# A change to a kernel

A Trainium2 kernel in raw Bass. Each change is traced through the code before it is run; then its result is given, and at the end why.

## The inputs

The reference program's inputs, by name, type and shape:

~~~text
x: float32 [128, 128, 128]
adj: float32 [128, 128]
L0_gnn_edge_bias: float32 [128, 128]
L0_gnn_gate_weight: float32 [128, 1]
L0_gnn_bias_gate: float32 [128, 1]
L0_gnn_out_edge_bias: float32 [128, 128]
L0_gnn_out_gate_weight: float32 [128, 1]
L0_gnn_out_bias_gate: float32 [128, 1]
L0_gnn_loop_gate: float32 [128, 1]
L1_gnn_Wg0: float32 [128, 128]
L1_gnn_bg0: float32 [128]
L1_gnn_Wg1: float32 [128, 128]
L1_gnn_bg1: float32 [128]
L1_gnn_Wih: float32 [4, 512, 128]
L1_gnn_Whh: float32 [4, 512, 128]
L1_gnn_bih: float32 [4, 512]
L1_gnn_bhh: float32 [4, 512]
L2_gnn_W1: float32 [256, 128]
L2_gnn_b1: float32 [256]
L2_gnn_g1: float32 [256]
L2_gnn_be1: float32 [256]
L2_gnn_W2: float32 [128, 256]
L2_gnn_b2: float32 [128]
L2_gnn_g2: float32 [128]
L2_gnn_be2: float32 [128]
L3_gnn_W: float32 [128, 384]
~~~

## The kernel

This version passes the check below. Parts that the changes do not touch are left out, as marked.

~~~python
from contextlib import ExitStack
# ... lines 2 to 7 stand in the diff
B, N, D = 128, 128, 128
GB = 4
S = 2
NIT = B // (GB * S)
NG = B // GB
C = GB * N
H1 = 2
NH, HD = 4, 32
EPS = 1e-5
MASKED = -3.0e38
MAXW = 4
GI, GF, GG, GO = range(4)
class Steps:
    def __init__(self, *names):
        self.at = {n: k + 1 for k, n in enumerate(names)}
        self.total = len(names)
    def done(self, it, name):
        return it * self.total + (self.total + self.at[name])
    def done_before(self, it, name):
        return it * self.total + self.at[name]
UNITS = [(1, 0, N, 0, GB // 2), (1, 0, N, GB // 2, GB // 2)]
UNITS += [(p, j, N // p, 0, GB) for p in range(2, MAXW + 1) for j in range(p)]
NU = len(UNITS)
PRE_PE = Steps("gates", "in", "out", "ax0", "xw0", "xw1", "ax1")
PRE_DVE = Steps("gates", "in", "out", "acc_in", "acc_out", "y", "stats", "aggr", "x1", "xw0", "xw1")
PRE_ACT = Steps("gates", "loop", "ax0", "h1", "h2")
PRE_POOL = Steps("veps", "rstd")
CELL_PE = Steps(*[f"{u}{x}" for u in range(NU) for x in ("ig", "fo")])
CELL_ACT = Steps(*[f"{u}{x}" for u in range(NU) for x in (("i", "g", "o", "t") if UNITS[u][1] == 0 else ("i", "g", "f", "o", "t"))])
CELL_DVE = Steps(*[f"{u}{x}" for u in range(NU) for x in (("c", "h") if UNITS[u][1] == 0 else ("ig", "fc", "c", "h"))])
POST_PE = Steps("hT", "agg", "w1a", "w1b")
POST_DVE = Steps("y", "stats", "aggr", "x2", "bna", "bnb")
POST_ACT = Steps("agg")
# ... lines 41 to 48 stand in the diff
    4: [("pre", 0, "out"), ("pre", 0, "acc_in"), ("keep", 0, "keep")],
    5: [("pre", 1, "out"), ("pre", 1, "acc_in"), ("keep", 1, "keep")],
    6: [("post", 0, "x2")], 7: [("post", 1, "x2")], 8: [("pre", 0, "y")], 9: [("post", 0, "agg"), ("pre", 1, "y")],
    10: [("post", 1, "agg"), ("pre", 0, "stats")], 11: [("pre", 1, "stats")],
    12: [("pre", 0, "x1")], 13: [("pre", 1, "x1")], 14: [("post", 0, "w1a"), ("pre", 0, "ax0")],
    15: [("post", 1, "w1a"), ("pre", 1, "ax0")], 16: [("pre", 0, "xw0")], 17: [("pre", 0, "h1"), ("pre", 1, "xw0")],
    18: [("post", 0, "w1b"), ("pre", 0, "xw1"), ("pre", 1, "h1")], 19: [("post", 1, "w1b"), ("pre", 1, "xw1")],
    20: [("pre", 0, "ax1")], 21: [("pre", 1, "ax1")],
}
SHIFT = {"pre": 1, "keep": 0, "post": -1}
IN_PE, IN_ACT = Steps("zt"), Steps("z")
IN_DVE, IN_POOL = Steps("y", "stats", "aggr", "x3"), Steps("veps", "rstd")
QKV_PE, QKV_ACT = Steps("x3t", "k", "q", "v"), Steps("x3t", "k", "q", "v")
ATT_PE = Steps("sc0", "sc1", "sc2", "pt0", "sc3", "pt1", "pv0", "pt2", "pv1", "pt3", "pv2", "pv3")
ATT_ACT = Steps("exp0", "exp1", "pt0", "exp2", "pt1", "exp3", "pt2", "pt3")
ATT_DVE = Steps("m0", "max0", "m1", "max1", "m2", "max2", "m3", "max3")
ATT_POOL = Steps("sub0", "sub1", "sub2", "sub3")
SAVE_ACT = Steps("x3k")
# ... lines 67 to 72 stand in the diff
    with eng.Fori(1, NIT - ahead) as it:
        body(it)
    for it in range(NIT - ahead, NIT + 1):
        body(it)
# ... lines 77 to 84 stand in the diff
            return ap.rearrange("p a b -> p (a b)")
        bank = [top.enter_context(nc.psum_tensor(f"bank{k}", [128, 512], F32)) for k in range(8)]
        tile = [b[:].rearrange("p (g c) -> p g c", g=GB) for b in bank]
        agg_all = sb("agg_all", [128, B, N])
        ident = sb("ident", [128, 128])
        minus_half = sb("minus_half", [128, GB])
        w1T = sb("w1T", [128, H1 * 128])
        w2T = sb("w2T", [128, H1, 128])
        w3 = sb("w3", [128, 3 * D])
        mask = sb("mask", [128, 128])
        bn1_stats = sb("bn1_stats", [128, H1, NG, 6])
        bn2_stats = sb("bn2_stats", [128, NG, 6])
        bn1_par = sb("bn1_par", [128, 3, H1])
        bn2_par = sb("bn2_par", [128, 3])
        carrier = sem("carrier")
        adj_in, consts_in, weights_in = sem("adj_in"), sem("consts_in"), sem("weights_in")
        def settle(eng):
            eng.sem_inc(carrier, 1)
        with ExitStack() as one:
            def sb1(name, shape):
                return sb(name, shape, one)
            adj, adjT = sb1("adj", [128, 128]), sb1("adjT", [128, 128])
            w_inT, w_outT = sb1("w_inT", [128, 128]), sb1("w_outT", [128, 128])
            a_hatT = sb1("a_hatT", [128, 128])
# ... lines 109 to 117 left out
            x_f = [sb1(f"x_f{s}", [128, GB, N]) for s in range(S)]
# ... lines 119 to 123 left out
            hT = [sb1(f"hT{s}", [128, GB, N]) for s in range(S)]
            seq = [sb1(f"seq{s}", [128, GB, N]) for s in range(S)]
# ... lines 126 to 130 left out
            agg = [sb1(f"agg{s}", [128, GB, N]) for s in range(S)]
# ... lines 132 to 137 left out
            with ExitStack() as zero:
                pool_set, dve_set, dve_link, pe_set = (sem(n, zero) for n in ("pool_set", "dve_set", "dve_link", "pe_set"))
                tmp, tmp2, origin, an = (sb(n, [128, 128], zero) for n in ("tmp", "tmp2", "origin", "an"))
                with nc.Block() as block:
# ... lines 142 to 148 left out
                    def _(sp):
                        for dst, src in adj_loads:
                            sp.dma_start(dst[:], src).then_inc(adj_in, 16)
                        for dst, src in loads:
                            sp.dma_start(dst[:], src).then_inc(consts_in, 16)
                        sp.dma_start(gate_b[:, 0:2], t["gate_b"]).then_inc(consts_in, 16)
                    @block.gpsimd
                    def _(pool):
# ... lines 157 to 165 left out
                    def _(dve):
# ... lines 167 to 186 left out
                        nc.vector.tensor_tensor(deg[:, 5:6], deg[:, 1:2], deg[:, 2:3], ALU.subtract).then_inc(dve_link, 1)
# ... lines 188 to 199 left out
                    def _(pe):
# ... lines 201 to 204 left out
            x_in = [sem(f"x_in{s}", one) for s in range(S)]
            x2_out = [sem(f"x2_out{s}", one) for s in range(S)]
            agg_out = [sem(f"agg_out{s}", one) for s in range(S)]
            pre_pe, pre_act, pre_dve, pre_pool, keep_pool, cell_pe, cell_act, cell_dve, post_pe, post_act, post_dve, post_pool = (
                [sem(f"{n}{s}", one) for s in range(S)]
# ... lines 210 to 215 left out
            weight_loads = [(wihT, t["wihT"]), (whhT, t["whhT"]), (w1T, t["w1T"]), (w2T, t["w2T"]), (w3, t["w3"])]
            def group(it, s):
                return bass.ds(it * (S * GB) + s * GB, GB)
            def body_of(unit, piece):
                def body(it):
                    def fill(k):
                        for stage, s, name in FILL[k]:
                            if exists(it + SHIFT[stage]):
                                piece(stage, it + SHIFT[stage], s, name)
                    for u in range(NU):
                        for s in range(S):
                            k = S * u + s
                            if exists(it):
                                unit(it, s, u, lambda k=k: fill(k))
                            else:
                                fill(k)
                return body
            with nc.Block() as block:
                @block.sync
                def _(sp):
                    for s in range(S):
                        sp.sem_inc(x2_out[s], 16)
                        sp.sem_inc(agg_out[s], 16)
                    def body(it):
                        if exists(it - 1):
                            for s in range(S):
                                sp.wait_ge(post_dve[s], POST_DVE.done(it - 1, "x2"))
                                settle(sp)
                                sp.dma_start(x2_dram[:, group(it - 1, s), :], x2[s][:]).then_inc(x2_out[s], 16)
                                sp.wait_ge(post_act[s], POST_ACT.done(it - 1, "agg"))
                                settle(sp)
                                sp.dma_start(agg_all[:, group(it - 1, s), :], agg[s][:]).then_inc(agg_out[s], 16)
                        if exists(it + 2):
                            for s in range(S):
                                sp.wait_ge(pre_dve[s], PRE_DVE.done_before(it + 2, "y"))
                                settle(sp)
                                sp.wait_ge(pre_pe[s], PRE_PE.done_before(it + 2, "gates"))
                                settle(sp)
                                sp.dma_start(x_t[s][:], t["x_t"][:, group(it + 2, s), :]).then_inc(x_in[s], 16)
                                sp.dma_start(x_f[s][:], t["x_f"][:, group(it + 2, s), :]).then_inc(x_in[s], 16)
                    body(-2)
                    for dst, src in weight_loads:
                        sp.dma_start(dst[:], src).then_inc(weights_in, 16)
# ... lines 259 to 264 left out
                    for s in range(S):
                        sp.wait_ge(agg_out[s], 16 * NIT + 16)
                        sp.wait_ge(x2_out[s], 16 * NIT + 16)
                @block.tensor
                def _(pe):
                    for s in range(S):
                        pe.sem_inc(pre_pe[s], PRE_PE.total)
                        pe.sem_inc(cell_pe[s], CELL_PE.total)
                        pe.sem_inc(post_pe[s], POST_PE.total)
# ... lines 274 to 280 left out
                    def pre(it, s, name):
                        if name == "gates":
                            pe.wait_ge(pre_act[s], PRE_ACT.done_before(it, "h2"))
# ... lines 284 to 287 left out
                        elif name == "in":
                            pe.wait_ge(pre_dve[s], PRE_DVE.done(it, "gates"))
                            pe.matmul(PB[s][:], w_inT[:], flat(x_t[s][:]), start=True, stop=True).then_inc(pre_pe[s], 1)
                        elif name == "out":
                            pe.wait_ge(pre_dve[s], PRE_DVE.done(it, "in"))
                            pe.matmul(PB[s][:], w_outT[:], flat(x_t[s][:]), start=True, stop=True).then_inc(pre_pe[s], 1)
# ... lines 294 to 296 left out
                        elif name == "xw0":
                            pe.wait_ge(pre_act[s], PRE_ACT.done(it, "ax0"))
                            pe.matmul(PB[s][:], wg0[:], flat(axT[s][:]), start=True, stop=True).then_inc(pre_pe[s], 1)
                        elif name == "xw1":
                            pe.wait_ge(pre_act[s], PRE_ACT.done(it, "h1"))
# ... lines 302 to 305 left out
                    def cell(it, s, u, inside):
# ... lines 307 to 320 left out
                        if u == 0:
                            pe.wait_ge(pre_act[s], PRE_ACT.done(it, "h2"))
                            pe.wait_ge(cell_act[s], CELL_ACT.done_before(it, f"{NU - 1}o"))
# ... lines 324 to 341 left out
                    def post(it, s, name):
                        if name == "hT":
                            pe.wait_ge(cell_dve[s], CELL_DVE.done(it, f"{NU - 1}h"))
                            pe.wait_ge(post_dve[s], POST_DVE.done_before(it, "bnb"))
# ... lines 346 to 349 left out
                        elif name == "w1a":
                            pe.wait_ge(post_act[s], POST_ACT.done(it, "agg"))
                            pe.matmul(QB[s][:], w1T[:, 0:128], flat(agg[s][:]), start=True, stop=True).then_inc(post_pe[s], 1)
                        elif name == "w1b":
                            pe.wait_ge(post_dve[s], POST_DVE.done(it, "bna"))
                            pe.matmul(QB[s][:], w1T[:, 128:256], flat(agg[s][:]), start=True, stop=True).then_inc(post_pe[s], 1)
                    def piece(stage, it, s, name):
                        if stage != "keep":
                            (pre if stage == "pre" else post)(it, s, name)
                    body = body_of(cell, piece)
# ... lines 360 to 363 left out
                def _(act):
                    for s in range(S):
                        act.sem_inc(pre_act[s], PRE_ACT.total)
                        act.sem_inc(cell_act[s], CELL_ACT.total)
                        act.sem_inc(post_act[s], POST_ACT.total)
                    def piece(stage, it, s, name):
                        if name == "gates":
                            act.wait_ge(pre_dve[s], PRE_DVE.done(it, "gates"))
                            act.activation(sg[s][:], gz[s][:], ACT.Sigmoid).then_inc(pre_act[s], 1)
                        elif name == "in":
                            act.wait_ge(pre_act[s], PRE_ACT.done(it, "gates"))
                            for b in range(GB):
                                last = act.activation(y1[s][:, b, :], x_t[s][:, b, :], ACT.Copy, scale=sg[s][:, b, 2:3])
                            last.then_inc(pre_act[s], 1)
                        elif name == "ax0":
                            act.wait_ge(pre_pe[s], PRE_PE.done(it, "ax0"))
                            act.activation(axT[s][:], PT[s], ACT.Copy).then_inc(pre_act[s], 1)
                        elif name == "h1":
                            act.wait_ge(pre_dve[s], PRE_DVE.done(it, "xw0"))
                            act.activation(h1T[s][:], xw[s][:], ACT.Relu).then_inc(pre_act[s], 1)
                        elif name == "ax1":
                            act.wait_ge(pre_pe[s], PRE_PE.done(it, "ax1"))
                            act.activation(hT[s][:], PT[s], ACT.Relu).then_inc(pre_act[s], 1)
                        elif name == "agg":
                            act.wait_ge(agg_out[s], it * 16 + 16)
                            act.wait_ge(post_pe[s], POST_PE.done(it, "agg"))
                            act.activation(agg[s][:], QT[s], ACT.Copy).then_inc(post_act[s], 1)
                    def cell(it, s, u, inside):
                        p, j, nw, b0, nb = UNITS[u]
                        n = nw * nb
                        def gate(dst, g, func):
                            k, at = {GI: (0, 0), GG: (0, 256), GF: (1, 0), GO: (1, 256)}[g]
                            col = 4 * (p - 1) + g
                            act.activation(dst[s][:, 0:n], GATE[s][k][:, at:at + n], func,
                                           bias=b_cell[:, col:col + 1]).then_inc(cell_act[s], 1)
# ... lines 399 to 406 left out
                        if u == 0:
                            act.wait_ge(cell_dve[s], CELL_DVE.done_before(it, f"{NU - 1}h"))
# ... lines 409 to 412 left out
                    over(act, body_of(cell, piece))
                @block.vector
                def _(dve):
                    for s in range(S):
                        dve.sem_inc(pre_dve[s], PRE_DVE.total)
                        dve.sem_inc(cell_dve[s], CELL_DVE.total)
                        dve.sem_inc(post_dve[s], POST_DVE.total)
                    def pre(it, s, name):
                        def own(step):
                            dve.wait_ge(pre_dve[s], PRE_DVE.done(it, step))
                        def wide(m):
                            return m[:].unsqueeze(1).broadcast_to([128, GB, m.shape[-1]])
# ... lines 425 to 449 left out
                        elif name == "stats":
                            own("y")
                            settle(dve)
                            for b in range(GB):
                                last = dve.bn_stats(ln_s[s][:, b, :], y1[s][:, b, :])
                            last.then_inc(pre_dve[s], 1)
                            own("stats")
                            settle(dve)
# ... lines 458 to 460 left out
                        elif name == "x1":
                            dve.wait_ge(keep_pool[s], KEEP.done_before(it, "keep"))
                            dve.wait_ge(pre_pool[s], PRE_POOL.done(it, "rstd"))
                            settle(dve)
                            for b in range(GB):
                                last = dve.tensor_scalar(x1[s][:, b, :], y1[s][:, b, :], ln_mv[s][:, b, 0:1],
                                                         ln_r[s][:, b:b + 1], ALU.subtract, ALU.mult)
# ... lines 468 to 471 left out
                    def cell(it, s, u, inside):
# ... lines 473 to 483 left out
                        if u == 0:
                            dve.wait_ge(post_pe[s], POST_PE.done_before(it, "hT"))
                        dve.wait_ge(cell_act[s], CELL_ACT.done(it, f"{u}t"))
                        if j == p - 1:
                            o = seq[s][:, b0:b0 + nb, bass.ds(j, nw, p)] if p > 1 else seq[s][:, b0:b0 + nb, :]
# ... lines 489 to 492 left out
                    def post(it, s, name):
                        def own(step):
                            dve.wait_ge(post_dve[s], POST_DVE.done(it, step))
                            settle(dve)
# ... lines 497 to 500 left out
                        elif name == "stats":
                            own("y")
                            for b in range(GB):
                                last = dve.bn_stats(post_s[s][:, b, :], y2[s][:, b, :])
                            last.then_inc(post_dve[s], 1)
                            own("stats")
# ... lines 507 to 509 left out
                        elif name == "x2":
                            dve.wait_ge(x2_out[s], it * 16 + 16)
                            dve.wait_ge(post_pool[s], POST_POOL.done(it, "rstd"))
                            settle(dve)
                            for b in range(GB):
                                last = dve.tensor_scalar(x2[s][:, b, :], y2[s][:, b, :], post_mv[s][:, b, 0:1],
                                                         post_r[s][:, b:b + 1], ALU.subtract, ALU.mult)
                            last.then_inc(post_dve[s], 1)
                        elif name in ("w1a", "w1b"):
                            dve.wait_ge(post_pe[s], POST_PE.done(it, name))
                            settle(dve)
                            stats = bn1_stats[:, int(name == "w1b"), bass.ds(it * S + s, 1), :]
                            dve.bn_stats(stats.rearrange("p a b -> p (a b)"), QB[s][:]).then_inc(post_dve[s], 1)
                    def piece(stage, it, s, name):
                        if stage != "keep":
                            (pre if stage == "pre" else post)(it, s, name)
                    over(dve, body_of(cell, piece))
                @block.gpsimd
                def _(pool):
                    for s in range(S):
                        pool.sem_inc(pre_pool[s], PRE_POOL.total)
                        pool.sem_inc(keep_pool[s], KEEP.total)
                        pool.sem_inc(post_pool[s], POST_POOL.total)
                    def rstd(r, mv, done, steps, it):
                        settle(pool)
# ... lines 535 to 537 left out
                    def piece(stage, it, s, name):
                        if stage == "pre" and name == "stats":
                            pool.wait_ge(pre_dve[s], PRE_DVE.done(it, "aggr"))
                            rstd(ln_r[s], ln_mv[s], pre_pool[s], PRE_POOL, it)
                        elif name == "stats":
                            pool.wait_ge(post_dve[s], POST_DVE.done(it, "aggr"))
                            rstd(post_r[s], post_mv[s], post_pool[s], POST_POOL, it)
                        elif name == "keep":
                            pool.wait_ge(post_dve[s], POST_DVE.done_before(it, "y"))
                            settle(pool)
                            pool.wait_ge(pre_dve[s], PRE_DVE.done(it, "x1"))
                            settle(pool)
                            pool.tensor_copy(x1k[s][:], x1[s][:]).then_inc(keep_pool[s], 1)
                    over(pool, body_of(lambda it, s, u, inside: inside(), piece))
        bn1_mv = sb("bn1_mv", [128, H1, 2])
        bn1_scale, bn1_shift = sb("bn1_scale", [128, H1]), sb("bn1_shift", [128, H1])
        bn2_mv = sb("bn2_mv", [128, 2])
        bn2_scale, bn2_shift = sb("bn2_scale", [128, 1]), sb("bn2_shift", [128, 1])
        bn_tmp = sb("bn_tmp", [128, 2 * H1])
        def bn_dve(dve, s_dve, s_pool, n, stats, mv, b, g, be, scale, shift):
            count = [0]
            def step(ins):
                ins.then_inc(s_dve, 1)
                count[0] += 1
                dve.wait_ge(s_dve, count[0])
            for k in range(n):
                step(dve.bn_aggr(mv[k], stats[k]))
            mean_ap = bn_mean(mv, n)
            step(dve.tensor_tensor(bn_tmp[:, 0:n], mean_ap, b, ALU.add))
            step(dve.tensor_tensor(bn_tmp[:, n:2 * n], b, bn_tmp[:, 0:n], ALU.subtract))
            dve.wait_ge(s_pool, 2)
            step(dve.tensor_tensor(scale, scale, g, ALU.mult))
            step(dve.tensor_tensor(bn_tmp[:, 0:n], bn_tmp[:, n:2 * n], scale, ALU.mult))
            step(dve.tensor_tensor(shift, bn_tmp[:, 0:n], be, ALU.add))
            return count[0]
        def bn_mean(mv, n):
            return bn1_mv[:, :, 0] if n == H1 else bn2_mv[:, 0:1]
        def bn_pool(pool, s_dve, s_pool, n, var, scale):
            pool.wait_ge(s_dve, n)
            pool.tensor_scalar(scale, var, EPS, None, ALU.add).then_inc(s_pool, 1)
            pool.wait_ge(s_pool, 1)
# ... lines 579 to 644 stand in the diff
            bn2_dve, bn2_pool = sem("bn2_dve", three), sem("bn2_pool", three)
            fixed_set = sem("fixed_set", three)
            x2_in, out_done = ([sem(f"{n}{s}", three) for s in range(S)] for n in ("x2_in", "out_done"))
            in_pe, in_act, in_dve, in_pool, qkv_pe, qkv_act, att_pe, att_act, att_dve, att_pool, save_act, out_dve, out_pool, out_act = (
                [sem(f"{n}{s}", three) for s in range(S)]
                for n in ("in_pe", "in_act", "in_dve", "in_pool", "qkv_pe", "qkv_act", "att_pe", "att_act", "att_dve",
                          "att_pool", "save_act", "out_dve", "out_pool", "out_act"))
            x2b = [sb3(f"x2b{s}", [128, GB, D]) for s in range(S)]
            z, ya, yc, x3, x3k, x3T, qT, fin = ([sb3(f"{n}{s}", [128, GB, D]) for s in range(S)]
                                                    for n in ("z", "ya", "yc", "x3_", "x3k", "x3T", "qT", "fin"))
            kH = [sb3(f"kH{s}", [128, GB, NH, N]) for s in range(S)]
            v = [sb3(f"v{s}", [128, GB, NH, HD + 1]) for s in range(S)]
            pr = [[sb3(f"pr{s}{b}", [128, NH, N]) for b in range(GB)] for s in range(S)]
            prT = [sb3(f"prT{k}", [128, NH, N]) for k in range(2)]
            mx = [sb3(f"mx{s}", [128, GB, NH]) for s in range(S)]
            rec = [sb3(f"rec{s}", [128, GB, NH]) for s in range(S)]
            in_s, out_s = ([sb3(f"{n}{s}", [128, GB, 6]) for s in range(S)] for n in ("in_s", "out_s"))
            in_mv, out_mv = ([sb3(f"{n}{s}", [128, GB, 2]) for s in range(S)] for n in ("in_mv", "out_mv"))
            in_r, out_r, out_mr, out_sh = ([sb3(f"{n}{s}", [128, GB]) for s in range(S)]
                                           for n in ("in_r", "out_r", "out_mr", "out_sh"))
            PTB = [tile[0], tile[1]]
            OB = [bank[6 + k][:, 0:2 * NH * (HD + 1)].rearrange("p (b h e) -> p b h e", b=2, h=NH) for k in range(2)]
            SB, ST = bank[2:6], tile[2:6]
            X3T_T, K_B, Q_B, V_B, Z_T = 3, 0, 1, 1, 2
            BN2_DONE = 1 + 5
# ... lines 670 to 687 stand in the diff
            with nc.Block() as block:
                @block.sync
                def _(sp):
                    for s in range(S):
                        sp.sem_inc(out_done[s], 16)
                    def load(it, s):
                        sp.wait_ge(in_dve[s], IN_DVE.done_before(it, "y"))
                        settle(sp)
                        sp.dma_start(x2b[s][:], x2_dram[:, group3(it, s), :]).then_inc(x2_in[s], 16)
                    def store(it, s):
                        sp.wait_ge(out_act[s], OUT_ACT.done(it, "out"))
                        settle(sp)
                        sp.dma_start(out[:, group3(it, s), :], fin[s][:]).then_inc(out_done[s], 16)
                    def body(it):
                        for s in range(S):
                            each(it, s, 4, load)
                            each(it, s, -2, store)
                    over(sp, body, 2)
                    for s in range(S):
                        sp.wait_ge(out_done[s], 16 * NIT + 16)
                @block.gpsimd
                def _(pool):
                    for sems, steps in ((in_pool, IN_POOL), (att_pool, ATT_POOL), (out_pool, OUT_POOL)):
                        for s in range(S):
                            pool.sem_inc(sems[s], steps.total)
# ... lines 713 to 716 left out
                    def rstd(r, mv, done, steps, it):
                        settle(pool)
# ... lines 719 to 721 left out
                    def sub(it, s, b):
                        pool.wait_ge(att_dve[s], ATT_DVE.done(it, f"max{b}"))
                        pool.tensor_tensor(pr[s][b][:], pr[s][b][:], mx[s][:, b, :].unsqueeze(2).broadcast_to([128, NH, N]),
                                           ALU.subtract).then_inc(att_pool[s], 1)
# ... lines 726 to 732 left out
                    def last_norm(it, s):
                        pool.wait_ge(out_act[s], OUT_ACT.done_before(it, "out"))
# ... lines 735 to 739 left out
                        settle(pool)
                        pool.tensor_scalar(out_sh[s][:], out_mr[s][:], -1.0, None, ALU.mult).then_inc(out_pool[s], 1)
                    def slot(it, s, b):
                        if b == 3:
                            each(it, s, -1, residual)
                        each(it, s, 0, sub, b)
                        if b == 0:
                            each(it, s, 2, in_norm)
                        if b == 1:
                            each(it, s, -2, last_norm)
                    over(pool, halves(slot), 2)
                @block.tensor
                def _(pe):
                    for sems, steps in ((in_pe, IN_PE), (qkv_pe, QKV_PE), (att_pe, ATT_PE)):
                        for s in range(S):
                            pe.sem_inc(sems[s], steps.total)
                    def turn_tile(dst, src):
                        for b in range(GB):
                            last = pe.transpose(dst[:, b, :], src[:, b, :], ident[:])
                        return last
                    def other(it, s, sems, steps, name):
                        if s:
                            pe.wait_ge(sems[0], steps.done(it, name))
                        else:
                            pe.wait_ge(sems[1], steps.done_before(it, name))
                    def zt(it, s):
                        other(it, s, in_dve, IN_DVE, "y")
                        if not isinstance(it, int) or S * it + s >= 3:
                            jt, js = shift(it, s, -3)
                            pe.wait_ge(att_dve[js], ATT_DVE.done(jt, "m2"))
                        pe.wait_ge(in_act[s], IN_ACT.done(it, "z"))
                        turn_tile(ST[Z_T], z[s]).then_inc(in_pe[s], 1)
                    def x3t(it, s):
                        pe.wait_ge(att_dve[s], ATT_DVE.done_before(it, "m3"))
# ... lines 774 to 776 left out
                    def k(it, s):
                        other(it, s, att_dve, ATT_DVE, "m0")
                        pe.wait_ge(qkv_act[s], QKV_ACT.done(it, "x3t"))
                        pe.matmul(SB[K_B][:], w3[:, D:2 * D], flat(x3T[s][:]), start=True, stop=True).then_inc(qkv_pe[s], 1)
                    def q(it, s):
                        other(it, s, att_dve, ATT_DVE, "m1")
                        pe.matmul(SB[Q_B][:], w3[:, 0:D], flat(x3T[s][:]), start=True, stop=True).then_inc(qkv_pe[s], 1)
# ... lines 784 to 788 left out
                    def scores(it, s, b):
# ... lines 790 to 793 left out
                        if b == 2 and exists(it + 1):
                            pe.wait_ge(in_dve[s], IN_DVE.done(it + 1, "y"))
                        if b == 3:
                            jt, js = shift(it, s, 1)
                            if exists(jt):
                                pe.wait_ge(qkv_act[js], QKV_ACT.done(jt, "x3t"))
                            else:
                                other(it, s, att_dve, ATT_DVE, "m3")
                        pe.matmul(SB[b][:], qT[s][:, b, :], flat(kH[s][:, b]), start=True, stop=True).then_inc(att_pe[s], 1)
# ... lines 803 to 816 left out
                    def slot(it, s, b):
                        if b == 0:
                            each(it, s, 0, scores, 0)
                        if b == 3:
                            each(it, s, 3, zt)
                        each(it, s, 1, (x3t, k, q, vee)[b])
                        graph(it, s, b, 2, turn)
                        if b < 3:
                            each(it, s, 0, scores, b + 1)
                        graph(it, s, b, 3, values)
                    pe.wait_ge(fixed_set, 2 * S)
                    over(pe, halves(slot), 2)
                @block.scalar
                def _(act):
                    for sems, steps in ((in_act, IN_ACT), (qkv_act, QKV_ACT), (att_act, ATT_ACT), (save_act, SAVE_ACT),
                                        (out_act, OUT_ACT)):
                        for s in range(S):
                            act.sem_inc(sems[s], steps.total)
                    act.wait_ge(bn2_dve, BN2_DONE)
                    act.wait_ge(fixed_set, 2 * S)
                    def norm(dst, src, r, sh):
                        for b in range(GB):
                            last = act.activation(dst[:, b, :], src[:, b, :], ACT.Identity, bias=sh[:, b:b + 1],
                                                  scale=r[:, b:b + 1])
                        return last
                    def batch_norm(it, s):
                        act.wait_ge(in_pe[s], IN_PE.done_before(it, "zt"))
                        settle(act)
                        act.activation(z[s][:], agg_all[:, group3(it, s), :], ACT.Identity, bias=bn2_shift[:, 0:1],
                                       scale=bn2_scale[:, 0:1]).then_inc(in_act[s], 1)
                    def keep(it, s):
                        act.wait_ge(out_pool[s], OUT_POOL.done_before(it, "y"))
                        act.wait_ge(in_dve[s], IN_DVE.done(it, "x3"))
                        act.activation(x3k[s][:], x3[s][:], ACT.Copy).then_inc(save_act[s], 1)
                    def copy(it, s, name, dst, src):
                        act.wait_ge(qkv_pe[s], QKV_PE.done(it, name))
                        act.activation(dst, src, ACT.Copy).then_inc(qkv_act[s], 1)
                    def x3t(it, s):
                        copy(it, s, "x3t", x3T[s][:], ST[X3T_T])
                    def k(it, s):
                        act.wait_ge(qkv_pe[s], QKV_PE.done(it, "k"))
                        for h in range(NH):
                            rows = slice(h * HD, (h + 1) * HD)
                            last = act.activation(kH[s][rows, :, h, :], ST[K_B][rows], ACT.Copy)
# ... lines 861 to 868 left out
                    def turned(it, s, b):
                        act.wait_ge(att_pe[s], ATT_PE.done(it, f"pt{b}"))
                        act.activation(prT[b % 2][:], PTB[b % 2], ACT.Copy).then_inc(att_act[s], 1)
                    def last_norm(it, s):
                        act.wait_ge(out_pool[s], OUT_POOL.done(it, "shift"))
# ... lines 874 to 887 left out
                def _(dve):
                    for sems, steps in ((in_dve, IN_DVE), (att_dve, ATT_DVE), (out_dve, OUT_DVE)):
                        for s in range(S):
                            dve.sem_inc(sems[s], steps.total)
# ... lines 892 to 894 left out
                    def norm_stats(it, y, st, mv, done, steps):
# ... lines 896 to 899 left out
                        dve.wait_ge(done, steps.done(it, "stats"))
# ... lines 901 to 911 left out
                    def in_norm(it, s):
                        dve.wait_ge(save_act[s], SAVE_ACT.done_before(it, "x3k"))
                        dve.wait_ge(qkv_pe[s], QKV_PE.done_before(it, "x3t"))
# ... lines 915 to 926 left out
                    def over_sums(it, s):
# ... lines 928 to 933 left out
                        dve.wait_ge(out_act[s], OUT_ACT.done_before(it, "out"))
# ... lines 935 to 983 left out
~~~

## The check

Each version is built for the chip and then run in the instruction-level simulator with its race detector on. The run must end, and the outputs must be finite and agree with the reference within bounds. A version can fail by a data race, a semaphore race, a deadlock, NaN or inf, wrong values, a read of memory that it has not written, or a refusal by the build. The simulator fills memory that was never written with NaN and refuses most reads of bytes that still belong to an earlier tile.

## Change 1, to the kernel above

~~~diff
--- before.py
+++ after.py
@@ -2,6 +2,7 @@
 import concourse.bass as bass
 from concourse import mybir
 F32 = mybir.dt.float32
+F32R = mybir.dt.float32r
 ALU = mybir.AluOpType
 ACT = mybir.ActivationFunctionType
 AX = mybir.AxisListType.X
@@ -41,8 +42,10 @@
 POST_POOL = Steps("veps", "rstd")
 KEEP = Steps("keep")
 MLP_PE = Steps("w1a", "w1b", "w2")
-MLP_ACT = Steps("h0", "h1", "out")
-MLP_DVE = Steps("bn")
+MLP_ACT = Steps("h0", "h1", "hi1", "out")
+MLP_DVE = Steps("hi0", "lo0", "bn")
+MLP_POOL = Steps("lo1")
+CUT = Steps("agg")
 FILL = {
     0: [("post", 0, "hT"), ("pre", 0, "gates")], 1: [("post", 1, "hT"), ("pre", 1, "gates")],
     2: [("pre", 0, "in"), ("post", 0, "stats")], 3: [("pre", 1, "in"), ("post", 1, "stats")],
@@ -67,6 +70,12 @@
 OUT_DVE, OUT_POOL, OUT_ACT = Steps("rec", "att", "stats", "aggr"), Steps("y", "veps", "rstd", "mr", "shift"), Steps("out")
 def exists(it):
     return not isinstance(it, int) or 0 <= it < NIT
+def shift(it, s, n):
+    return it + (s + n) // S, (s + n) % S
+def each(it, s, n, piece, *args):
+    jt, js = shift(it, s, n)
+    if exists(jt):
+        piece(jt, js, *args)
 def over(eng, body, ahead=1, first=None):
     for it in range(-ahead if first is None else first, 1):
         body(it)
@@ -77,8 +86,15 @@
 def build(nc, t, out):
     x2_dram = nc.dram_tensor("x2_dram", (N, B, D), F32, kind="Internal").ap()
     with ExitStack() as top:
-        def sb(name, shape, ctx=top):
-            return ctx.enter_context(nc.sbuf_tensor(name, shape, F32))
+        def sb(name, shape, ctx=top, dtype=F32):
+            return ctx.enter_context(nc.sbuf_tensor(name, shape, dtype))
+        def parts(name, shape, ctx=top):
+            return [sb(f"{name}_{k}", shape, ctx, F32R) for k in ("hi", "lo")]
+        def split_matmul(pe, dst, weights, moving, start=True, stop=True):
+            (w_hi, w_lo), (m_hi, m_lo) = weights, moving
+            pe.matmul(dst, w_hi, m_hi, start=start, stop=False)
+            pe.matmul(dst, w_lo, m_hi, start=False, stop=False)
+            return pe.matmul(dst, w_hi, m_lo, start=False, stop=stop)
         def sem(name, ctx=top):
             return ctx.enter_context(nc.semaphore(name))
         def flat(ap):
@@ -579,66 +595,133 @@
             pool.tensor_tensor(scale, scale, minus_half[:, 0:n], ALU.pow).then_inc(s_pool, 1)
         with ExitStack() as two:
             bn1_dve, bn1_pool = sem("bn1_dve", two), sem("bn1_pool", two)
-            mlp_pe, mlp_act, mlp_dve = ([sem(f"{n}{s}", two) for s in range(S)] for n in ("mlp_pe", "mlp_act", "mlp_dve"))
+            w_hi_done, w_lo_done = sem("w_hi_done", two), sem("w_lo_done", two)
+            mlp_pe, mlp_act, mlp_dve, mlp_pool, cut_dve, cut_pool = (
+                [sem(f"{n}{s}", two) for s in range(S)]
+                for n in ("mlp_pe", "mlp_act", "mlp_dve", "mlp_pool", "cut_dve", "cut_pool"))
+            w1s, w2s = parts("w1s", [128, H1 * 128], two), parts("w2s", [128, H1, 128], two)
+            aggs = [parts(f"aggs{s}", [128, GB, N], two) for s in range(S)]
             hid1 = [sb(f"hid1_{s}", [128, H1, C], two) for s in range(S)]
+            hids = [parts(f"hids{s}", [128, H1, C], two) for s in range(S)]
             BN1_DONE = H1 + 5
             W1B = [[bank[0], bank[1]], [bank[2], bank[3]]]
             W2B = [bank[4], bank[5]]
+            def cols(it, s):
+                return agg_all[:, bass.ds(it * (S * GB) + s * GB, GB), :]
+            def whole(hi):
+                return hi.bitcast(F32)
+            def groups(group):
+                def body(it):
+                    for s in range(S):
+                        group(it, s)
+                return body
             with nc.Block() as block:
-                def cols(it, s):
-                    return agg_all[:, bass.ds(it * (S * GB) + s * GB, GB), :]
                 @block.gpsimd
                 def _(pool):
+                    for s in range(S):
+                        pool.sem_inc(mlp_pool[s], MLP_POOL.total)
+                        pool.sem_inc(cut_pool[s], CUT.total)
+                    for k, (w, (hi, lo)) in enumerate(((w1T, w1s), (w2T, w2s))):
+                        pool.wait_ge(w_hi_done, k + 1)
+                        pool.tensor_tensor(lo[:], w[:], whole(hi[:]), ALU.subtract).then_inc(w_lo_done, 1)
+                    def agg_lo(it, s):
+                        pool.wait_ge(cut_dve[s], CUT.done(it, "agg"))
+                        settle(pool)
+                        pool.tensor_tensor(aggs[s][1][:], cols(it, s), whole(aggs[s][0][:]), ALU.subtract).then_inc(cut_pool[s], 1)
+                    def lo1(it, s):
+                        pool.wait_ge(mlp_act[s], MLP_ACT.done(it, "hi1"))
+                        pool.tensor_tensor(hids[s][1][:, 1, :], hid1[s][:, 1, :], whole(hids[s][0][:, 1, :]),
+                                           ALU.subtract).then_inc(mlp_pool[s], 1)
+                    def group(it, s):
+                        each(it, s, 2, agg_lo)
+                        each(it, s, 0, lo1)
+                    body = groups(group)
+                    body(-1)
                     bn_pool(pool, bn1_dve, bn1_pool, H1, bn1_mv[:, :, 1], bn1_scale[:])
+                    over(pool, body, first=0)
                 @block.tensor
                 def _(pe):
                     for s in range(S):
                         pe.sem_inc(mlp_pe[s], MLP_PE.total)
-                    with pe.Fori(0, NIT) as it:
-                        for s in range(S):
-                            for h in range(H1):
-                                pe.wait_ge(mlp_act[s], MLP_ACT.done_before(it, f"h{h}"))
-                                settle(pe)
-                                pe.matmul(W1B[s][h][:], w1T[:, h * 128:(h + 1) * 128], cols(it, s), start=True,
-                                          stop=True).then_inc(mlp_pe[s], 1)
-                        for s in range(S):
-                            pe.wait_ge(mlp_act[s], MLP_ACT.done_before(it, "out"))
-                            pe.wait_ge(mlp_dve[s], MLP_DVE.done_before(it, "bn"))
-                            for h in range(H1):
-                                pe.wait_ge(mlp_act[s], MLP_ACT.done(it, f"h{h}"))
-                                last = pe.matmul(W2B[s][:], w2T[:, h, :], hid1[s][:, h, :], start=(h == 0),
-                                                 stop=(h == H1 - 1))
-                            last.then_inc(mlp_pe[s], 1)
+                    pe.wait_ge(w_lo_done, 2)
+                    def first(it, s):
+                        for h in range(H1):
+                            pe.wait_ge(mlp_act[s], MLP_ACT.done_before(it, f"h{h}"))
+                            pe.wait_ge(cut_pool[s], CUT.done(it, "agg"))
+                            split_matmul(pe, W1B[s][h][:], [w[:, h * 128:(h + 1) * 128] for w in w1s],
+                                         [flat(a[:]) for a in aggs[s]]).then_inc(mlp_pe[s], 1)
+                    def second(it, s):
+                        pe.wait_ge(mlp_act[s], MLP_ACT.done_before(it, "out"))
+                        pe.wait_ge(mlp_dve[s], MLP_DVE.done_before(it, "bn"))
+                        pe.wait_ge(mlp_dve[s], MLP_DVE.done(it, "lo0"))
+                        split_matmul(pe, W2B[s][:], [w[:, 0, :] for w in w2s], [h[:, 0, :] for h in hids[s]], stop=False)
+                        pe.wait_ge(mlp_pool[s], MLP_POOL.done(it, "lo1"))
+                        split_matmul(pe, W2B[s][:], [w[:, 1, :] for w in w2s], [h[:, 1, :] for h in hids[s]],
+                                     start=False).then_inc(mlp_pe[s], 1)
+                    def group(it, s):
+                        each(it, s, -1, second)
+                        each(it, s, 1, first)
+                    over(pe, groups(group))
                 @block.scalar
                 def _(act):
                     for s in range(S):
                         act.sem_inc(mlp_act[s], MLP_ACT.total)
+                    for w, (hi, lo) in ((w1T, w1s), (w2T, w2s)):
+                        act.activation(hi[:], w[:], ACT.Copy).then_inc(w_hi_done, 1)
                     act.wait_ge(bn1_dve, BN1_DONE)
-                    with act.Fori(0, NIT) as it:
-                        for s in range(S):
-                            for h, name in enumerate(("w1a", "w1b")):
-                                act.wait_ge(mlp_pe[s], MLP_PE.done(it, name))
-                                act.activation(hid1[s][:, h, :], W1B[s][h][:], ACT.Relu, bias=bn1_shift[:, h:h + 1],
-                                               scale=bn1_scale[:, h:h + 1]).then_inc(mlp_act[s], 1)
-                        for s in range(S):
-                            act.wait_ge(mlp_dve[s], MLP_DVE.done(it, "bn"))
-                            settle(act)
-                            act.activation(cols(it, s), W2B[s][:].rearrange("p (b n) -> p b n", b=GB),
-                                           ACT.Copy).then_inc(mlp_act[s], 1)
+                    def hidden(it, s):
+                        for h, name in enumerate(("w1a", "w1b")):
+                            if h:
+                                act.wait_ge(mlp_pool[s], MLP_POOL.done_before(it, "lo1"))
+                            else:
+                                act.wait_ge(mlp_dve[s], MLP_DVE.done_before(it, "lo0"))
+                            act.wait_ge(mlp_pe[s], MLP_PE.done(it, name))
+                            act.activation(hid1[s][:, h, :], W1B[s][h][:], ACT.Relu, bias=bn1_shift[:, h:h + 1],
+                                           scale=bn1_scale[:, h:h + 1]).then_inc(mlp_act[s], 1)
+                        act.wait_ge(mlp_pe[s], MLP_PE.done_before(it, "w2"))
+                        act.wait_ge(mlp_act[s], MLP_ACT.done(it, "h1"))
+                        act.activation(hids[s][0][:, 1, :], hid1[s][:, 1, :], ACT.Copy).then_inc(mlp_act[s], 1)
+                    def output(it, s):
+                        act.wait_ge(mlp_dve[s], MLP_DVE.done(it, "bn"))
+                        settle(act)
+                        act.activation(cols(it, s), W2B[s][:].rearrange("p (b n) -> p b n", b=GB),
+                                       ACT.Copy).then_inc(mlp_act[s], 1)
+                    def group(it, s):
+                        each(it, s, -2, output)
+                        each(it, s, 0, hidden)
+                    over(act, groups(group))
                 @block.vector
                 def _(dve):
                     for s in range(S):
                         dve.sem_inc(mlp_dve[s], MLP_DVE.total)
+                        dve.sem_inc(cut_dve[s], CUT.total)
+                    def agg_hi(it, s):
+                        dve.wait_ge(mlp_pe[s], MLP_PE.done_before(it, "w1b"))
+                        settle(dve)
+                        dve.tensor_copy(aggs[s][0][:], cols(it, s)).then_inc(cut_dve[s], 1)
+                    def half0(it, s):
+                        dve.wait_ge(mlp_act[s], MLP_ACT.done(it, "h0"))
+                        dve.wait_ge(mlp_pe[s], MLP_PE.done_before(it, "w2"))
+                        dve.tensor_copy(hids[s][0][:, 0, :], hid1[s][:, 0, :]).then_inc(mlp_dve[s], 1)
+                        dve.wait_ge(mlp_dve[s], MLP_DVE.done(it, "hi0"))
+                        dve.tensor_tensor(hids[s][1][:, 0, :], hid1[s][:, 0, :], whole(hids[s][0][:, 0, :]),
+                                          ALU.subtract).then_inc(mlp_dve[s], 1)
+                    def stats(it, s):
+                        dve.wait_ge(mlp_pe[s], MLP_PE.done(it, "w2"))
+                        settle(dve)
+                        dve.bn_stats(bn2_stats[:, bass.ds(it * S + s, 1), :].rearrange("p a b -> p (a b)"),
+                                     W2B[s][:]).then_inc(mlp_dve[s], 1)
+                    def group(it, s):
+                        each(it, s, -2, stats)
+                        each(it, s, 2, agg_hi)
+                        each(it, s, 0, half0)
+                    body = groups(group)
+                    body(-1)
                     n = bn_dve(dve, bn1_dve, bn1_pool, H1, [bn1_stats[:, h, :, :].rearrange("p a b -> p (a b)") for h in range(H1)],
                                [bn1_mv[:, h, :] for h in range(H1)], bn1_par[:, 0, :], bn1_par[:, 1, :], bn1_par[:, 2, :],
                                bn1_scale[:], bn1_shift[:])
                     assert n == BN1_DONE
-                    with dve.Fori(0, NIT) as it:
-                        for s in range(S):
-                            dve.wait_ge(mlp_pe[s], MLP_PE.done(it, "w2"))
-                            settle(dve)
-                            dve.bn_stats(bn2_stats[:, bass.ds(it * S + s, 1), :].rearrange("p a b -> p (a b)"),
-                                         W2B[s][:]).then_inc(mlp_dve[s], 1)
+                    over(dve, body, first=0)
         with ExitStack() as three:
             def sb3(name, shape):
                 return sb(name, shape, three)
@@ -670,18 +753,12 @@
             SCALE = float(1.0 / HD ** 0.5)
             def group3(it, s):
                 return bass.ds(it * (S * GB) + s * GB, GB)
-            def shift(it, s, n):
-                return it + (s + n) // S, (s + n) % S
             def halves(slot):
                 def body(it):
                     for s in range(S):
                         for b in range(GB):
                             slot(it, s, b)
                 return body
-            def each(it, s, n, piece, *args):
-                jt, js = shift(it, s, n)
-                if exists(jt):
-                    piece(jt, js, *args)
             def graph(it, s, b, lag, piece):
                 n = (b - lag) // GB
                 each(it, s, n, piece, (b - lag) % GB)
~~~

### Trace

1. Hunks in order.
- A name `F32R`.
- `MLP_ACT` becomes h0, h1, hi1, out; `MLP_DVE` becomes hi0, lo0, bn; `MLP_POOL` and `CUT` have one step each.
- `shift` and `each` move to module level.
- `sb` gains a dtype; `parts` and `split_matmul` are new.
- The second phase is rewritten. New semaphores: w_hi_done, w_lo_done, mlp_pool, cut_dve, cut_pool. New float32r buffers: w1s, w2s, aggs, hids. Same banks: W1B on 0 to 3, W2B on 4 and 5. Every engine now runs skewed groups.
- Local `shift` and `each` are removed from the third phase.

2. Names and shapes. The third phase still finds `shift(it, s, -3)` and `each`, now global; the parameter `shift` of `bn_dve` is local to that function. Each matmul has a 128x128 stationary slice (`w[:, h * 128:(h + 1) * 128]` or `w[:, 0, :]`) and a moving operand of 512 columns (`flat(a[:])` is 4*128; `h[:, 0, :]` is C = 512). The output is one 2 KiB fp32 bank, the most the Trainium skill's PSUM page allows one matmul. Both operands are float32r, in SBUF.

3. Space per partition in this phase: w1s 2048, w2s 2048, aggs 8192, hid1 8192, hids 16384, together 36,864 bytes. `agg_all` takes 65,536 and the other permanent buffers shown are a few KiB. The sum is far below the limit.

4. Loop trips. Number a group k = 2*it + s, 0 to 31; NIT = 16. `over` runs body(-1), body(0), Fori 1 to 14, body(15), body(16). At slot g:
- DVE does stats(g-2), agg_hi(g+2), half0(g).
- Pool does agg_lo(g+2), lo1(g).
- PE does second(g-1), first(g+1).
- ACT does output(g-2), hidden(g).

DVE and Pool call `body(-1)` by hand and then use `first=0`, so no trip is lost or doubled. Slot -2 gives agg_hi(0), slot -1 gives agg_hi(1) and first(0). Slot 32 gives second(31), stats(30) and output(30); slot 33 gives stats(31) and output(31). In the Fori the shifted iteration stays within 0 to 15, so treating a symbolic index as existing is safe.

5. Does each increment order match its Steps, per s?
- PE: first(k), second(k) at slot k+1, then first(k+2) in that same slot. This is w1a, w1b, w2.
- ACT: hidden(k) gives h0, h1, hi1; at slot k+2 output(k) comes before hidden(k+2).
- DVE: half0(k) gives hi0, lo0; stats(k) comes at slot k+2 before half0(k+2).

Each semaphore has one incrementing engine, seeded by that engine. Example: `CUT.done(0, "agg")` = 2, seed 1 plus one increment. `MLP_PE.done_before(1, "w1b")` = 5, seed 3 plus first(0)'s two. No wait can be met by a different engine's increment.

6. Startup. Could bn_dve and bn_pool block the prologue? Pool first waits on `w_hi_done`, which ACT raises before `act.wait_ge(bn1_dve, BN1_DONE)`. DVE's agg_hi(0) and agg_hi(1) need `done_before(0, "w1b")` = 2, met by PE's seed of 3. Pool then does agg_lo(0) and agg_lo(1), then bn_pool. DVE enters bn_dve after its two cuts, and its steps count 2 + 2 + 3 = 7 = H1 + 5. PE's first(0) needs w_lo_done and cut_pool, beside the `mlp_act` counts that ACT's seed of 4 meets. The startup runs through.

7. A middle trip, k = 10.
- first(10) at PE slot 9 needs ACT's h0/h1 of 8 and cut_pool(10), from Pool slot 8.
- agg_lo(10) follows lo1(7) on Pool and needs agg_hi(10), DVE slot 8, after stats(6).
- stats(6) needs second(6), PE slot 7. agg_hi(10) needs first(8), also PE slot 7, just after.
- half0(8) needs h0(8) and w2 of 6. ACT reaches hidden(8) after output(6), which needs stats(6), already earlier on DVE.
- second(8), PE slot 9, needs lo0(8) and lo1(8). Pool's lo1(8) comes after agg_lo(10), whose chain ends in first(8), earlier on PE.

Every dependency points to an earlier slot or earlier in the slot, so no cycle appears. At slot 0, agg_hi(2) needs first(0) from PE slot -1, so the edge agrees.

8. Is `aggs` safe to overwrite? agg_hi(k) has `dve.wait_ge(mlp_pe[s], MLP_PE.done_before(it, "w1b"))`, so both halves of first(k-2) have read hi and lo. PE had itself waited on cut_pool, so Pool's read of hi is over too. Pool's lo write waits on cut_dve, which follows that PE wait. PE's reads wait on cut_pool, which covers hi through Pool's wait on DVE. Closed by transitivity.

9. hid1 and hids. Half 0: ACT overwrites after `MLP_DVE.done_before(it, "lo0")`; DVE writes hi0 and lo0 after w2 of k-2, with an own wait on hi0 between, which the Trainium skill's VectorE page says a same-engine read after write needs. Half 1: hid1 is overwritten after Pool's lo1 of k-2; hi1 waits on w2 of k-2 and on its own h1; Pool's lo write follows hi1, so it follows PE's old reads as well. second reads half 0 after lo0 and half 1 after lo1. Every byte is written before use.

10. PSUM. Does a group lose its partial sum? In W2B, `start=True` comes only on the first of six matmuls; the second call passes `start=False`. Only second(k) writes that bank, and PE has no other matmul between its two calls. Each W1B group of three has its own bank. Readers: PE reuses W1B after h0/h1 of k-2, and W2B after both bn and out of k-2; ACT's read of W2B waits on bn, so DVE and ACT do not share the bank in time. No bank conflict.

11. agg_all. output(k) overwrites columns that agg_hi and agg_lo read. It waits on bn(k), hence second(k), hence first(k) earlier on PE, hence cut_pool(k). Other groups use disjoint columns. Accesses at a loop-dependent offset (agg_hi, agg_lo, stats, output) keep `settle` after their waits. The removed PE `settle` went with the dynamic read that PE no longer makes.

12. Weights. ACT writes w1s/w2s hi, Pool subtracts after `w_hi_done` k+1, PE waits for 2. w1T and w2T were loaded in an earlier block; its wait on weights_in is among left-out lines.

13. Legality and values. GpSimd touches only SBUF; PSUM is read by ACT and DVE. Each float32r operand is written under a float32r dtype, so hi is produced as that type, and `whole` reads its bits as F32 for the subtraction. Three products omit only lo*lo, a second-order term. The Trainium skill does not say how float32r rounds or whether the builder takes Pool's float32r output; that is the remaining uncertainty, not a demonstrated fault.

14. Weighing. No ordering, count or space fault was found. The riskiest new access is Pool's write of hids lo half 1 against PE's earlier read, closed by `act.wait_ge(mlp_pe[s], MLP_PE.done_before(it, "w2"))` before hi1. The forecast is a pass, with a refusal or precision loss over float32r as the residual risk.

Verdict before the run: it passes the check (chance of passing: 83 in 100).

### Result

The version passed the check.

## Why change 1 passed

A near version failed with a data race:

~~~text
RaceCondition: Single-core race (core 0)
READ(hids0_hi) without proper synchronization with prior op WRITE(hids0_hi) which is DVE instruction #2430, but this READ is only synchronized with DVE instructions through #2429.
Prior Instruction I-3429 : DVE TensorCopy wait:S[mlp_pe0]>=3 out=[dt.float32r@hids0_hi_set:[[1024, 128], [1, 512]]] in=[dt.float32@hid1_0_set:[[1024, 128], [1, 512]]]  update:S[mlp_dve0]++1
Current Instruction I-3431 : DVE TensorTensor wait:S[mlp_dve0]>=6 out=[dt.float32r@hids0_lo_set:[[1024, 128], [1, 512]]] in=[dt.float32@hid1_0_set:[[1024, 128], [1, 512]], dt.float32@hids0_hi_set:[[1024, 128], [1, 512]]] op=AluOpType.subtract  update:S[mlp_dve0]++1
~~~

From that version to this one (the hunks that bear on the fault; 4 others are left out):

~~~diff
--- before.py
+++ after.py
@@ -44,6 +44,7 @@
 MLP_PE = Steps("w1a", "w1b", "w2")
 MLP_ACT = Steps("h0", "h1", "hi1", "out")
-MLP_DVE = Steps("agg_hi", "hi0", "lo0", "bn")
-MLP_POOL = Steps("agg_lo", "lo1")
+MLP_DVE = Steps("hi0", "lo0", "bn")
+MLP_POOL = Steps("lo1")
+CUT = Steps("agg")
 FILL = {
     0: [("post", 0, "hT"), ("pre", 0, "gates")], 1: [("post", 1, "hT"), ("pre", 1, "gates")],
@@ -596,6 +597,7 @@
             bn1_dve, bn1_pool = sem("bn1_dve", two), sem("bn1_pool", two)
             w_hi_done, w_lo_done = sem("w_hi_done", two), sem("w_lo_done", two)
-            mlp_pe, mlp_act, mlp_dve, mlp_pool = ([sem(f"{n}{s}", two) for s in range(S)]
-                                                  for n in ("mlp_pe", "mlp_act", "mlp_dve", "mlp_pool"))
+            mlp_pe, mlp_act, mlp_dve, mlp_pool, cut_dve, cut_pool = (
+                [sem(f"{n}{s}", two) for s in range(S)]
+                for n in ("mlp_pe", "mlp_act", "mlp_dve", "mlp_pool", "cut_dve", "cut_pool"))
             w1s, w2s = parts("w1s", [128, H1 * 128], two), parts("w2s", [128, H1, 128], two)
             aggs = [parts(f"aggs{s}", [128, GB, N], two) for s in range(S)]
@@ -692,8 +695,9 @@
                     for s in range(S):
                         dve.sem_inc(mlp_dve[s], MLP_DVE.total)
+                        dve.sem_inc(cut_dve[s], CUT.total)
                     def agg_hi(it, s):
                         dve.wait_ge(mlp_pe[s], MLP_PE.done_before(it, "w1b"))
                         settle(dve)
-                        dve.tensor_copy(aggs[s][0][:], cols(it, s)).then_inc(mlp_dve[s], 1)
+                        dve.tensor_copy(aggs[s][0][:], cols(it, s)).then_inc(cut_dve[s], 1)
                     def half0(it, s):
                         dve.wait_ge(mlp_act[s], MLP_ACT.done(it, "h0"))
~~~

The easiest place to break was DVE's private pair: `hids[s][0][:, 0, :]` is written by `tensor_copy` and read by the subtraction right behind it. The line that protects it is `dve.wait_ge(mlp_dve[s], MLP_DVE.done(it, "hi0"))`, and it works only if increments arrive in the order that `Steps` lists.

The near version had `Steps("agg_hi", "hi0", "lo0", "bn")`, with `agg_hi` incrementing `mlp_dve`. The pipeline issues agg_hi(k+2) before half0(k), for the same s. For s = 0, it = 0 the semaphore went 4 (seed), 5 (agg_hi of it 0), 6 (agg_hi of it 1), then 7 (hi0). The wait is done(0, "hi0") = 4 + 2 = 6, so the count met it before the copy completed. The message names that pair: I-3429 writes `hids0_hi`, and I-3431 waits `S[mlp_dve0]>=6`, synchronized only through #2429.

The passing version moves the early step to `cut_dve` with `CUT`. Then mlp_dve goes 3, 4 at hi0, and done(0, "hi0") = 3 + 1 = 4, so only the copy can satisfy it. The counting rule comes from the code and the pair from the message. The Trainium skill's VectorE page adds that DRAIN does not make a same-engine read after write safe; this pair on a chip is not run.

The trace in hindsight. The forecast was right. Step 5 decided it: it compared the issue order of PE, ACT and DVE with the step order per s and found that they agree. Step 9 then used the own wait on hi0, which is sound only because of that.



The result settles step 13's doubt as far as the check goes: the build takes Pool's float32r output, and the three-product split stays within bounds. How a chip rounds float32r is not run. Step 12 rested on left-out lines for `weights_in`. Step 5 did not single out agg_hi, which runs ahead of half0, as the reason for a separate `CUT` counter.

To carry over. when a software-pipelined rewrite counts several steps of different lag on one semaphore, list the increments per semaphore in issue order for the first trips and compare them with the `Steps` order; a step that runs ahead of that order needs its own counter, or an issue order that agrees with `Steps`.
